# A change to a kernel

A Trainium2 kernel in raw Bass. Each change is traced through the code before it is run; then its result is given, and at the end why.

## The inputs

From the reference program:

~~~python
kernel_name = 'mk_cond_resid_d1_seqx_r2_a332c3'
_drawn_inputs = setup_inputs
def setup_inputs(seed: int=0):
    np.random.seed(seed)
    _w = jnp.asarray
    def _rec_inputs():
        import jax
        import jax.numpy as jnp
        _rk = jax.random.key(seed)
        x = -0.000125 + 0.9999 * jax.random.normal(jax.random.fold_in(_rk, 1), (32, 128, 512), jnp.float32)
        _lenS = 128 - jax.random.randint(jax.random.fold_in(_rk, 7), (32,), 0, max(1, 128 // 4) + 1, jnp.int32)
        _lenS2 = 128 - jax.random.randint(jax.random.fold_in(_rk, 8), (32,), 0, max(1, 128 // 4) + 1, jnp.int32)
        cond_1024 = -0.00493535 + 1.00056 * jax.random.normal(jax.random.fold_in(_rk, 11), (32, 512), jnp.float32)
        return (x, cond_1024)
    x, cond_1024 = _rec_inputs()
    def _L0_cond_setup():
        import jax, jax.numpy as jnp
        import numpy as np
        import math
        D = 512
        H = 512
        key = jax.random.key(seed)
        k1, k2, k3, k4 = jax.random.split(key, 4)
        x = jax.random.normal(k1, (64, 256, D), dtype=jnp.float32)
        h0 = jax.random.normal(k2, (64, H), dtype=jnp.float32)
        Wx = jax.random.normal(k3, (D, 4 * H), dtype=jnp.float32) / math.sqrt(D)
        Wh = jax.random.normal(k4, (H, 4 * H), dtype=jnp.float32) / math.sqrt(H)
        b = jnp.zeros((4 * H,), dtype=jnp.float32)
        return {'x': x, 'h0': h0, 'Wx': Wx, 'Wh': Wh, 'b': b}
    _L0_cond_all = _L0_cond_setup()
    _L0_cond_in = {k: v for k, v in _L0_cond_all.items() if k in ('Wx', 'Wh', 'b')}
    del _L0_cond_all
    return {'x': x, 'cond_1024': cond_1024, 'L0_cond_Wx': _L0_cond_in['Wx'], 'L0_cond_Wh': _L0_cond_in['Wh'], 'L0_cond_b': _L0_cond_in['b']}
def setup_inputs(seed=0):
    import zlib
    import numpy as np
    out = dict(_drawn_inputs(seed))
    spreads = {'L0_cond_b': (0.0, 0.1)}
    factors = {'cond_1024': 3.314}
    for name, (base, spread) in spreads.items():
        noise = np.random.default_rng([zlib.crc32(name.encode()), seed]).standard_normal(out[name].shape)
        drawn = base * np.exp(spread * noise) if base else spread * noise
        out[name] = jnp.asarray(drawn.astype(out[name].dtype))
    for name, factor in factors.items():
        out[name] = (out[name] * factor).astype(out[name].dtype)
    return out
~~~

## The kernel

This version passes the check below. Parts that the changes do not touch are left out, as marked.

~~~python
import concourse.bass as bass
from concourse import mybir
from contextlib import ExitStack
def lstm_residual_kernel(nc: bass.Bass, xT: bass.AP, h0T: bass.AP, wx: bass.AP, wh: bass.AP,
                         bias: bass.AP, out: bass.AP):
    fp32 = mybir.dt.float32
    fp16 = mybir.dt.float16
    i32 = mybir.dt.int32
    ALU = mybir.AluOpType
    ACT = mybir.ActivationFunctionType
    AX = mybir.AxisListType
    RMAX = bass.bass_isa.ReduceOp.max
    P, T, XC = xT.shape
    G = bias.shape[1]
    NS = 4
    B = P // NS
    KC = XC // B
    HS = G // 4
    C = 2
    U = 6
    YS = 6
    H2 = G // 2
    TS = 28
# ... lines 24 to 26 left out
    XB = XC // 2
    SW = 4 * C * XB
    TW = KC // 2 * NS * H2
    AHEAD = 5
    N32 = 7
    NA = 24
    W = NS * G
    XM = 8
    NX = T // XM
    NXA = NA // XM
    PIECE = 1024
    NP = KC * W // PIECE
    XU = 3 * KC
    LAG = 8
    OPEN = 13
    halves = [slice(0, HS // 2), slice(HS // 2, HS)]
    TINY = 2.0 ** -48
    EXPONENT = 0x7F800000
    W_ROOM = [2.0 ** -12, 2.0 ** -14 * W]
    X_ROOM = 2.0 ** -14 * XM * XC
    with ExitStack() as ctx:
        def sb(name, shape, dt=fp32):
            return ctx.enter_context(nc.sbuf_tensor(name, shape, dt))
        def sem(name):
            return ctx.enter_context(nc.semaphore(name))
        w32 = [sb(f"w{n}_32", [P, KC * W]) for n in "xh"]
        w_hi = [sb(f"w{n}_hi", [P, KC * W], fp16) for n in "xh"]
        w_lo = [sb(f"w{n}_lo", [P, KC * W], fp16) for n in "xh"]
        x_all = sb("x_all", [P, T * XC])
        x_hi = sb("x_hi", [P, U * XC], fp16)
        x_lo = sb("x_lo", [P, U * XC], fp16)
        zeros = x_hi
        bias_raw = sb("bias_raw", [P, G])
        x_abs = sb("x_abs", [P, XM * XC], fp16)
        y = sb("y", [P, YS, XC])
        g = sb("g", [P, HS])
        ifo = sb("ifo", [P, 3 * HS])
# ... lines 64 to 66 left out
        oT = sb("oT", [P, KC * B])
        tanhcT = sb("tanhcT", [P, KC * B])
        hT = sb("hT", [P, KC * B])
        hT_hi = sb("hT_hi", [P, KC * B], fp16)
# ... lines 71 to 78 left out
        z = [ctx.enter_context(nc.psum_tensor(f"z{i}", [P, G], fp32)) for i in range(U)]
        w_scale = [scl[:, 0:1], scl[:, 1:2]]
        inv_w = [scl[:, 2:3], scl[:, 3:4]]
        s_x, s_h, s_both, x_scale, h_scale, z_unscale, h_unscale, inv_x = (
            [scl[:, 4 + 8 * r + i:5 + 8 * r + i] for r in range(2)] for i in range(8))
# ... lines 84 to 105 left out
        t_summed = sem("t_summed")
        t_hi_ready = sem("t_hi_ready")
        t_lo_ready = sem("t_lo_ready")
        bias_o_ready = sem("bias_o_ready")
        seeded = sem("seeded")
        z_done = sem("z_done")
        if_ready = sem("if_ready")
        g_ready = sem("g_ready")
        o_ready = sem("o_ready")
        fc_ready = sem("fc_ready")
        ig_ready = sem("ig_ready")
        c_ready = sem("c_ready")
        cT_ready = sem("cT_ready")
        oT_ready = sem("oT_ready")
        tanhc_ready = sem("tanhc_ready")
        hT_ready = sem("hT_ready")
        hi_ready = sem("hi_ready")
        lo_ready = sem("lo_ready")
        y_ready = sem("y_ready")
        xs_hi = sem("xs_hi")
# ... lines 126 to 133 left out
        scales_ready = sem("scales_ready")
        w_hi_ready = [sem("wx_hi_ready"), sem("wh_hi_ready")]
        w_lo_ready = [sem("wx_lo_ready"), sem("wh_lo_ready")]
        xa_hi = w32[0][:, 0:3 * SW // 2].bitcast(fp16)
        xa_lo = w32[0][:, 3 * SW // 2:3 * SW].bitcast(fp16)
        sums = w32[0][:, 3 * SW:3 * SW + SW // 2]
        ev = w32[0][:, 2 * W:2 * W + H2]
        e7 = w32[0][:, 2 * W + H2:2 * W + 2 * H2]
        bias_d = w32[0][:, 2 * W + 2 * H2:2 * W + 3 * H2]
        bias_o = w32[0][:, 2 * W + 3 * H2:2 * W + 3 * H2 + G]
        t16 = w32[1][:, :].bitcast(fp16)
        t_hi = [t16[:, i * TW:(i + 1) * TW] for i in range(4)]
        t_lo = [t16[:, (4 + i) * TW:(5 + i) * TW] for i in range(4)]
        def wx_block(row, part, piece):
            first = (2 * row + piece) * W
            return w32[0][:, first:first + W].rearrange("p (j c) -> p j c", j=NS)[:, :, part * H2:(part + 1) * H2]
        def split_count(t):
            return 1 + (t - N32 + 1) // C
        block = ctx.enter_context(nc.Block())
        @block.sync
        def _(sp):
            def load_x(n):
                sp.dma_start(x_all[:, n * XM * XC:(n + 1) * XM * XC],
                             xT[:, n * XM:(n + 1) * XM, :]).then_inc(x_loaded[n], 16)
            def store(it, u):
                sp.wait_ge(y_ready, it * U + u + C)
                sp.dma_start(out[:, bass.ds(it * U + u, C), :],
                             y[:, u:u + C, :]).then_inc(stored[u // C], 16)
            sp.dma_start(bias_raw[:, :], bias).then_inc(bias_loaded, 16)
            sp.dma_start(x_all[:, 0:AHEAD * XC], xT[:, 0:AHEAD, :]).then_inc(x_first, 16)
            for n in range(2):
                for kc in range(KC):
                    sp.dma_start(w32[n][:, kc * W:(kc + 1) * W], (wx, wh)[n][:, kc, :]).then_inc(w_loaded[n][kc], 16)
                if n == 0:
                    sp.dma_start(hT[:, :], h0T).then_inc(h0_loaded, 16)
            sp.dma_start(x_all[:, AHEAD * XC:XM * XC], xT[:, AHEAD:XM, :]).then_inc(x_loaded[0], 16)
            for n in range(1, NX):
                load_x(n)
            with sp.Fori(1, T // U + 1) as it:
                for u in range(0, U, C):
                    store(it - 1, u)
            for u in range(0, T % U, C):
                store(T // U, u)
            for i in range(YS // C):
                sp.wait_ge(stored[i], 16 * (T // U + (1 if i * C < T % U else 0)))
        @block.tensor
        def _(pe):
            def product_kc(u, stationary, moving, cols, kc, last):
                for j in range(NS):
                    mm = pe.matmul(z[u][j * B:(j + 1) * B, :], stationary[:, cols + kc * B:cols + (kc + 1) * B],
                                   moving[:, kc * W + j * G:kc * W + (j + 1) * G], start=False,
                                   stop=last and kc == KC - 1, skip_group_check=True)
                return mm
            def product(u, stationary, moving, cols, last):
                for kc in range(KC):
                    mm = product_kc(u, stationary, moving, cols, kc, last)
                return mm
            def x_part(t, u, first=0, count=XU):
                if first == 0:
                    pe.wait_ge(seeded, t + 1)
                    pe.wait_ge(xs_lo, split_count(t))
                for i in range(first, first + count):
                    if i < KC:
                        product_kc(u, x_hi, w_hi[0], u * XC, i, False)
                    elif i < 2 * KC:
                        product_kc(u, x_hi, w_lo[0], u * XC, i - KC, False)
                    else:
                        product_kc(u, x_lo, w_hi[0], u * XC, i - 2 * KC, False)
            def h_part(t, u, k):
                for kc in range(KC):
                    if kc % 2 == 0:
                        pe.wait_ge(hi_ready, 2 * (t - N32) + kc // 2 + 1)
                    if kc == 0 and k is not None:
                        pe.wait_ge(c22_added, k)
                    product_kc(u, hT_hi, w_hi[1], 0, kc, False)
                product(u, hT_hi, w_lo[1], 0, False)
                pe.wait_ge(lo_ready, t - N32 + 1)
                product(u, hT_lo, w_hi[1], 0, True).then_inc(z_done, 1)
            def block_product(u, part, first, b_hi, b_lo, terms=(0, 1, 2)):
                for term in terms:
                    a, b = ((xa_hi, b_hi), (xa_hi, b_lo), (xa_lo, b_hi))[term]
                    for i in range(KC // 2):
                        for j in range(NS):
                            mm = pe.matmul(z[u][j * B:(j + 1) * B, part * H2:(part + 1) * H2],
                                           a[:, first + i * B:first + (i + 1) * B], b(i, j), start=False, stop=True,
                                           skip_group_check=True)
                return mm
            def wx_of(tile, row, part):
                def at(i, j):
                    first = (2 * row + i) * W + j * G + part * H2
                    return tile[:, first:first + H2]
                return at
            def t_of(tile):
                return lambda i, j: tile[:, (i * NS + j) * H2:(i * NS + j + 1) * H2]
# ... lines 228 to 230 left out
            def even_block(k, u, begin=True, go_on=True):
                n, o = (u // C + 2) % 3, (u // C + 1) % 3
                if begin:
                    pe.wait_ge(o_seeded, k + 1)
                    pe.wait_ge(xa_lo_ready, 2 * k + 2)
                    block_product(2 * n + 1, 1, n * SW, *b11).then_inc(p1_done, 1)
                if go_on:
                    block_product(2 * o, 0, o * SW + XB, *b21, terms=(2,))
                    pe.wait_ge(v_added, 2 * k)
                    block_product(2 * o + 1, 0, o * SW + 3 * XB, *t4)
                    block_product(2 * o + 1, 1, o * SW + 4 * XB, *t1).then_inc(p5_done, 1)
            def odd_block(k, u, begin=True, go_on=True):
                n, o = (u // C + 2) % 3, (u // C + 1) % 3
                if begin:
                    pe.wait_ge(c11_copied, k + 1)
                    block_product(2 * n + 1, 1, n * SW + 5 * XB, *t2)
                    block_product(2 * n + 1, 0, n * SW + 6 * XB, *t3).then_inc(p7_done, 1)
                    block_product(2 * n, 0, n * SW + XB, *b21, terms=(0, 1))
                if go_on:
                    pe.wait_ge(c12_copied, k)
                    block_product(2 * o, 1, o * SW + 7 * XB, *b22).then_inc(p3_done, 1)
            pe.wait_ge(zeros_set, 1)
            for i in range(U):
                for k in range(OPEN if i == U - 1 else 1):
                    for j in range(NS):
                        mm = pe.matmul(z[i][j * B:(j + 1) * B, :], zeros[:, 0:B], zeros[:, 0:G], start=True, stop=True)
                mm.then_inc(opened, 1)
            pe.wait_ge(x_first, 16)
            for kc in range(KC):
                pe.wait_ge(w_loaded[0][kc], 16)
                for t in range(AHEAD):
                    if kc == 0:
                        pe.wait_ge(seeded, t + 1)
                    product_kc(t, x_all, w32[0], t * XC, kc, False)
            pe.wait_ge(h0_loaded, 16)
            done = XU * N32
            for t in range(LOOP0 * U):
                if t == 0:
                    for kc in range(KC):
                        pe.wait_ge(w_loaded[1][kc], 16)
                        mm = product_kc(0, hT, w32[1], 0, kc, True)
                    mm.then_inc(z_done, 1)
                    pe.wait_ge(x_loaded[0], 16)
                elif t < N32:
                    pe.wait_ge(hT_ready, t)
                    product(t % U, hT, w32[1], 0, True).then_inc(z_done, 1)
                else:
                    if t == N32:
                        pe.wait_ge(w_hi_ready[1], NP)
                        pe.wait_ge(w_lo_ready[1], NP)
                    h_part(t, t % U, t // C - Q0 + 1 if t >= TS and t % C == 1 else None)
                if t + AHEAD < N32:
                    pe.wait_ge(seeded, t + AHEAD + 1)
                    product((t + AHEAD) % U, x_all, w32[0], (t + AHEAD) * XC, False)
                else:
                    if t + AHEAD == N32:
                        pe.wait_ge(w_hi_ready[0], NP)
                        pe.wait_ge(w_lo_ready[0], NP)
                    for i in range(XU if t < LAG else XU - 1 if t < TS - 4 else XU // 3):
                        if done < XU * min(TS, t + AHEAD + 1):
                            x_part(done // XU, done // XU % U, done % XU, 1)
                            done += 1
                if t == TS - 3:
                    pe.wait_ge(t_lo_ready, 8)
                k = t // C + 2 - Q0
                if t % C == 0 and k >= 0:
# ... lines 297 to 315 left out
        def _(act):
            act.wait_ge(zeros_set, 1)
            nc.scalar.activation(warm[:, :], zeros[:, 0:1], ACT.Sigmoid)
            def gates(t, u, unscale):
                act.wait_ge(z_done, t + 1)
                z_if = z[u][:, 0:2 * HS].rearrange("p (a c) -> p a c", a=2)
                ifo_if = ifo[:, 0:2 * HS].rearrange("p (a c) -> p a c", a=2)
                for s in halves:
                    nc.scalar.activation(ifo_if[:, :, s], z_if[:, :, s], ACT.Sigmoid, scale=unscale).then_inc(if_ready, 1)
                    nc.scalar.activation(g[:, s], z[u][:, 3 * HS + s.start:3 * HS + s.stop], ACT.Tanh,
                                         scale=unscale).then_inc(g_ready, 1)
                nc.scalar.activation(ifo[:, 2 * HS:3 * HS], z[u][:, 2 * HS:3 * HS], ACT.Sigmoid,
                                     scale=unscale).then_inc(o_ready, 1)
                for k, s in enumerate(halves):
                    act.wait_ge(cT_ready, 2 * t + k + 1)
                    nc.scalar.activation(tanhcT[:, s], cT[:, s], ACT.Tanh).then_inc(tanhc_ready, 1)
            def seed(u, scale):
                nc.scalar.activation(z[u][:, :], bias_raw[:, :], ACT.Copy, scale=scale).then_inc(seeded, 1)
            def seed_pair(u):
                nc.scalar.activation(z[u][:, :], bias_o[:, :], ACT.Copy, scale=s_both[1]).then_inc(o_seeded, 1)
            def half_of(u, part):
                return z[u][:, part * H2:(part + 1) * H2]
            def after_even(k, u, begin=True, go_on=True):
                n, o = (u // C + 2) % 3, (u // C + 1) % 3
                if begin:
                    act.wait_ge(p1_done, k + 1)
                    nc.scalar.activation(half_of(2 * n, 0), half_of(2 * n + 1, 1), ACT.Copy).then_inc(c11_copied, 1)
                if go_on:
                    act.wait_ge(p5_done, k)
                    nc.scalar.activation(half_of(2 * o, 1), half_of(2 * o + 1, 1), ACT.Copy).then_inc(c12_copied, 1)
            def after_odd(k, u, first=False):
                n = (u // C + 2) % 3
                act.wait_ge(p7_done, k + 1)
                if not first:
                    act.wait_ge(v_added, 2 * k)
                nc.scalar.activation(ev[:, :], half_of(2 * n + 1, 1), ACT.Copy).then_inc(v_copied, 1)
                if not first:
                    act.wait_ge(c22_added, k)
                nc.scalar.activation(e7[:, :], half_of(2 * n + 1, 0), ACT.Copy).then_inc(v_copied, 1)
            def xa_hi_direct(q, k, slot, reuse=True):
                if reuse:
                    act.wait_ge(p3_done, k - 2)
                nc.scalar.activation(xa_hi[:, slot * SW:slot * SW + SW // 2], x_all[:, bass.ds(q * C * XC, C * XC)],
                                     ACT.Copy, scale=x_scale[1]).then_inc(xa_hi_ready, 1)
            def xa_hi_sums(k, slot):
                act.wait_ge(sums_ready, 4 * k + 4)
                nc.scalar.activation(xa_hi[:, slot * SW + SW // 2:(slot + 1) * SW], sums[:, :], ACT.Copy,
                                     scale=x_scale[1]).then_inc(xa_hi_ready, 1)
            def t_half(i, piece):
                s = slice(piece * TW // 2, (piece + 1) * TW // 2)
                src = wx_block(*((0, 1), (0, 0), (1, 1), (1, 0))[i], piece)
                nc.scalar.activation(t_hi[i][:, s].rearrange("p (j c) -> p j c", j=NS), src, ACT.Copy,
                                     scale=w_scale[0]).then_inc(t_hi_ready, 1)
            def x_mean(n):
                if n == 0:
                    act.wait_ge(x_first, 16)
                else:
                    act.wait_ge(x_magn_ready, n)
                act.wait_ge(x_loaded[n], 16)
                nc.scalar.activation(x_abs[:, :], x_all[:, n * XM * XC:(n + 1) * XM * XC], ACT.Abs,
                                     scale=1.0 / (XM * XC), accum_out=x_magn[:, n:n + 1]).then_inc(x_magn_ready, 1)
            act.wait_ge(bias_loaded, 16)
            for i in range(U):
                act.wait_ge(opened, i + 1)
                seed(i, 1.0)
            for kc in range(KC):
                act.wait_ge(w_loaded[1][kc], 16)
                nc.scalar.activation(w_hi[1][:, kc * W:(kc + 1) * W], w32[1][:, kc * W:(kc + 1) * W], ACT.Abs,
                                     scale=1.0 / W, accum_out=w_magn[1][:, kc:kc + 1]).then_inc(wh_magn_ready, 1)
            unscale_reg = act.alloc_register("unscale_reg")
            for t in range(LOOP0 * U):
                if t == N32:
                    act.reg_load(unscale_reg, z_unscale[0][0:1, :].bitcast(i32))
                if t == NA:
                    act.reg_load(unscale_reg, z_unscale[1][0:1, :].bitcast(i32))
                gates(t, t % U, 1.0 if t < N32 else unscale_reg)
                act.wait_ge(o_ready, t + 1)
                if t == 0:
                    for n in range(NXA):
                        x_mean(n)
                    act.wait_ge(wh_magn_ready, KC)
                if 1 <= t < 5:
                    if t == 1:
                        act.wait_ge(w_scale_ready, 2)
                    for p in range(2 * t - 2, 2 * t):
                        s = slice(p * PIECE, (p + 1) * PIECE)
                        nc.scalar.activation(w_hi[1][:, s], w32[1][:, s], ACT.Copy,
                                             scale=w_scale[1]).then_inc(w_hi_ready[1], 1)
                if t + U < N32:
                    seed(t % U, 1.0)
                elif t + U < TS:
                    r = 0 if t + U < NA else 1
                    act.wait_ge(scales_ready, r + 1)
                    seed(t % U, s_both[r])
                if 5 <= t < 12:
                    for n in range(NXA + 2 * (t - 5), min(NXA + 2 * (t - 4), NX)):
                        x_mean(n)
                if 14 <= t < 22:
                    i, piece = (t - 14) % 4, (t - 14) // 4
                    act.wait_ge(t_summed, 8)
                    t_half(i, piece)
                k = t // C + 2 - Q0
# ... lines 418 to 422 left out
                else:
                    if k >= 0:
                        after_odd(k, t % U, first=k == 0)
                    if t + U > TS:
                        if t + U == TS + 1:
                            act.wait_ge(bias_o_ready, 1)
                        seed_pair(t % U)
                    if k + 2 >= 0:
                        xa_hi_direct(k + 2 + Q0, k + 2, (k + 2 + Q0) % 3, reuse=k + 2 >= 3)
            with act.Fori(LOOP0, LOOP1) as it:
                for u in range(U):
                    gates(it * U + u, u, unscale_reg)
                    act.wait_ge(o_ready, it * U + u + 1)
                    k = it * 3 + u // C + 2 - Q0
                    if u % C == 0:
# ... lines 438 to 441 left out
                        seed_pair(u)
                        xa_hi_direct(k + 2 + Q0, k + 2, (u // C + 1) % 3)
            for t in range(LOOP1 * U, T):
                gates(t, t % U, unscale_reg)
                act.wait_ge(o_ready, t + 1)
                k = t // C + 2 - Q0
                if t % C == 0:
# ... lines 449 to 459 left out
        def _(dve):
# ... lines 461 to 463 left out
            count = [0]
            def link(ins):
                count[0] += 1
                ins.then_inc(scalar_done, 1)
                dve.wait_ge(scalar_done, count[0])
            def power(i):
                dve.wait_ge(all_ready, i + 1)
                link(nc.vector.tensor_scalar(pow2[:, i:i + 1], most_all[:, i:i + 1], TINY, None, ALU.max))
                link(nc.vector.tensor_scalar(pow2[:, i:i + 1].bitcast(i32), pow2[:, i:i + 1].bitcast(i32), EXPONENT,
                                             None, ALU.bitwise_and))
            def weight_scale(n):
                power(n)
                link(nc.vector.tensor_scalar(inv_w[n], pow2[:, n:n + 1], W_ROOM[n], None, ALU.mult))
                nc.vector.reciprocal(w_scale[n], inv_w[n]).then_inc(w_scale_ready, 1)
                dve.wait_ge(w_scale_ready, n + 1)
            def split_lo(n, p):
                s = slice(p * PIECE, (p + 1) * PIECE)
                dve.wait_ge(w_hi_ready[n], p + 1)
                nc.vector.scalar_tensor_tensor(out=w_lo[n][:, s], in0=w32[n][:, s], scalar=w_scale[n],
                                               in1=w_hi[n][:, s], op0=ALU.mult,
                                               op1=ALU.subtract).then_inc(w_lo_ready[n], 1)
            def x_most(r):
                dve.wait_ge(x_magn_ready, NXA if r == 0 else NX)
                nc.vector.tensor_reduce(most[:, 2 + r:3 + r], x_magn[:, 0:NXA] if r == 0 else x_magn[:, NXA:NX],
                                        AX.X, ALU.max).then_inc(most_ready, 1)
            def common_scales(r):
                power(2 + r)
                link(nc.vector.tensor_scalar(inv_x[r], pow2[:, 2 + r:3 + r], X_ROOM, None, ALU.mult))
                link(nc.vector.tensor_tensor(s_x[r], inv_x[r], inv_w[0], ALU.mult))
                link(nc.vector.tensor_scalar(s_h[r], inv_w[1], 2.0 ** -15, None, ALU.mult))
                link(nc.vector.tensor_tensor(z_unscale[r], s_x[r], s_h[r], ALU.max))
                link(nc.vector.reciprocal(s_both[r], z_unscale[r]))
                link(nc.vector.tensor_tensor(x_scale[r], s_both[r], inv_w[0], ALU.mult))
                link(nc.vector.tensor_tensor(h_scale[r], s_both[r], inv_w[1], ALU.mult))
                nc.vector.reciprocal(h_unscale[r], h_scale[r]).then_inc(scales_ready, 1)
                dve.wait_ge(scales_ready, r + 1)
            def split_x(t, n, u, r):
                src = x_all[:, bass.ds(t * XC, n * XC)]
                s = slice(u * XC, (u + n) * XC)
                nc.vector.tensor_scalar(x_hi[:, s], src, x_scale[r], None, ALU.mult).then_inc(xs_hi, 1)
                dve.wait_ge(xs_hi, split_count(t))
                nc.vector.scalar_tensor_tensor(out=x_lo[:, s], in0=src, scalar=x_scale[r], in1=x_hi[:, s],
                                               op0=ALU.mult, op1=ALU.subtract).then_inc(xs_lo, 1)
            def cell(t):
                def forget(k):
                    dve.wait_ge(if_ready, 2 * t + k + 1)
                    s = halves[k]
                    nc.vector.tensor_tensor(c[:, s], ifo[:, HS + s.start:HS + s.stop], c[:, s],
                                            ALU.mult).then_inc(fc_ready, 1)
                def let_in(k):
                    dve.wait_ge(g_ready, 2 * t + k + 1)
                    nc.vector.tensor_tensor(ig[:, halves[k]], ifo[:, halves[k]], g[:, halves[k]],
                                            ALU.mult).then_inc(ig_ready, 1)
                def add(k):
                    dve.wait_ge(fc_ready, 2 * t + k + 1)
                    dve.wait_ge(ig_ready, 2 * t + k + 1)
                    nc.vector.tensor_tensor(c[:, halves[k]], c[:, halves[k]], ig[:, halves[k]],
                                            ALU.add).then_inc(c_ready, 1)
                def turn(k):
                    dve.wait_ge(c_ready, 2 * t + k + 1)
                    nc.vector.transpose(cT[:, halves[k]], c[:, halves[k]]).then_inc(cT_ready, 1)
                forget(0)
                let_in(0)
                forget(1)
                add(0)
                let_in(1)
                turn(0)
                add(1)
                dve.wait_ge(o_ready, t + 1)
                nc.vector.transpose(oT[:, :], ifo[:, 2 * HS:3 * HS]).then_inc(oT_ready, 1)
                turn(1)
                dve.wait_ge(oT_ready, t + 1)
            def output(t, it, u, unscale):
                if u % C == 0 and not (isinstance(it, int) and it == 0):
                    dve.wait_ge(stored[u // C], 16 * it)
                dve.wait_ge(hT_ready, t + 1)
                nc.vector.scalar_tensor_tensor(out=y[:, u, :], in0=hT[:, :], scalar=unscale,
                                               in1=x_all[:, bass.ds(t * XC, XC)], op0=ALU.mult,
                                               op1=ALU.add).then_inc(y_ready, 1)
            def plain_h(t):
                dve.wait_ge(tanhc_ready, 2 * t + 2)
                nc.vector.tensor_tensor(hT[:, :], tanhcT[:, :], oT[:, :], ALU.mult).then_inc(hT_ready, 1)
            def scaled_h(t, r):
                for k, s in enumerate(halves):
                    dve.wait_ge(tanhc_ready, 2 * t + k + 1)
                    nc.vector.scalar_tensor_tensor(out=hT_hi[:, s], in0=tanhcT[:, s], scalar=h_scale[r],
                                                   in1=oT[:, s], op0=ALU.mult, op1=ALU.mult).then_inc(hi_ready, 1)
                nc.vector.scalar_tensor_tensor(out=hT[:, :], in0=tanhcT[:, :], scalar=h_scale[r], in1=oT[:, :],
                                               op0=ALU.mult, op1=ALU.mult).then_inc(hT_ready, 1)
                dve.wait_ge(hi_ready, 2 * (t - N32 + 2))
                dve.wait_ge(hT_ready, t + 1)
                nc.vector.tensor_tensor(hT_lo[:, :], hT[:, :], hT_hi[:, :], ALU.subtract).then_inc(lo_ready, 1)
            def t_sum(n):
                piece, i = n // 4, n % 4
                if i == 0:
                    a, b, op = (1, 1), (0, 1), ALU.subtract
                elif i == 1:
                    a, b, op = (0, 1), (0, 0), ALU.subtract
                elif i == 2:
                    a, b, op = (0, 0), (1, 1), ALU.add
                else:
                    a, b, op = (1, 0), (0, 0), ALU.subtract
                if n > 0:
                    dve.wait_ge(t_summed, n)
                nc.vector.tensor_tensor(wx_block(*a, piece), wx_block(*a, piece), wx_block(*b, piece),
                                        op).then_inc(t_summed, 1)
            def t_rest(n):
                i, piece = n % 4, n // 4
                s = slice(piece * TW // 2, (piece + 1) * TW // 2)
                src = wx_block(*((0, 1), (0, 0), (1, 1), (1, 0))[i], piece)
                dve.wait_ge(t_hi_ready, n + 1)
                nc.vector.scalar_tensor_tensor(out=t_lo[i][:, s].rearrange("p (j c) -> p j c", j=NS), in0=src,
                                               scalar=w_scale[0],
                                               in1=t_hi[i][:, s].rearrange("p (j c) -> p j c", j=NS), op0=ALU.mult,
                                               op1=ALU.subtract).then_inc(t_lo_ready, 1)
            def x_sums(q, k, again=True):
                a11, a12, a21, a22 = (x_all[:, bass.ds(q * C * XC + i * XB, XB)] for i in range(4))
                s1, s2, s3, s4 = (sums[:, i * XB:(i + 1) * XB] for i in range(4))
                if again:
                    dve.wait_ge(xa_hi_ready, 2 * k)
                    dve.wait_ge(xa_lo_ready, 2 * k)
                nc.vector.tensor_tensor(s1, a21, a22, ALU.add).then_inc(sums_ready, 1)
                nc.vector.tensor_tensor(s3, a11, a21, ALU.subtract).then_inc(sums_ready, 1)
                dve.wait_ge(sums_ready, 4 * k + 1)
                nc.vector.tensor_tensor(s2, s1, a11, ALU.subtract).then_inc(sums_ready, 1)
                dve.wait_ge(sums_ready, 4 * k + 3)
                nc.vector.tensor_tensor(s4, a12, s2, ALU.subtract).then_inc(sums_ready, 1)
            def xa_rest(q, k, slot):
                dve.wait_ge(xa_hi_ready, 2 * k + 1)
                s = slice(slot * SW, slot * SW + SW // 2)
                nc.vector.scalar_tensor_tensor(out=xa_lo[:, s], in0=x_all[:, bass.ds(q * C * XC, C * XC)],
                                               scalar=x_scale[1], in1=xa_hi[:, s], op0=ALU.mult,
                                               op1=ALU.subtract).then_inc(xa_lo_ready, 1)
                dve.wait_ge(xa_hi_ready, 2 * k + 2)
                s = slice(slot * SW + SW // 2, (slot + 1) * SW)
                nc.vector.scalar_tensor_tensor(out=xa_lo[:, s], in0=sums[:, :], scalar=x_scale[1], in1=xa_hi[:, s],
                                               op0=ALU.mult, op1=ALU.subtract).then_inc(xa_lo_ready, 1)
            def half_of(u, part):
                return z[u][:, part * H2:(part + 1) * H2]
            def after_even(k, u):
                o = (u // C + 1) % 3
                dve.wait_ge(c12_copied, k)
                nc.vector.tensor_tensor(half_of(2 * o + 1, 1), half_of(2 * o + 1, 1), e7[:, :],
                                        ALU.add).then_inc(c22_added, 1)
            def after_odd(k, u):
                n = (u // C + 2) % 3
                dve.wait_ge(v_copied, 2 * k + 2)
                nc.vector.tensor_tensor(half_of(2 * n + 1, 1), half_of(2 * n + 1, 1), bias_d[:, :],
                                        ALU.add).then_inc(v_added, 1)
                nc.vector.tensor_tensor(half_of(2 * n + 1, 0), half_of(2 * n + 1, 0), ev[:, :],
                                        ALU.add).then_inc(v_added, 1)
            def pair_bias():
                link(nc.vector.memset(bias_o[:, 0:H2], 0.0))
                link(nc.vector.tensor_copy(bias_o[:, H2:G], bias_raw[:, 0:H2]))
                link(nc.vector.tensor_tensor(bias_d[:, :], bias_raw[:, H2:G], bias_raw[:, 0:H2], ALU.subtract))
                link(nc.vector.tensor_scalar(bias_d[:, :], bias_d[:, :], s_both[1], None, ALU.mult))
                dve.nop().then_inc(bias_o_ready, 1)
            for kc in range(KC):
                dve.wait_ge(w_loaded[0][kc], 16)
                nc.vector.tensor_reduce(w_magn[0][:, kc:kc + 1], w32[0][:, kc * W:(kc + 1) * W], AX.X, ALU.max,
                                        apply_absolute_value=True).then_inc(wx_magn_ready, 1)
            dve.wait_ge(wx_magn_ready, KC)
            nc.vector.tensor_reduce(most[:, 0:1], w_magn[0][:, :], AX.X, ALU.max).then_inc(most_ready, 1)
            weight_scale(0)
            for p in range(NP):
                s = slice(p * PIECE, (p + 1) * PIECE)
                nc.vector.tensor_scalar(w_hi[0][:, s], w32[0][:, s], w_scale[0], None, ALU.mult).then_inc(w_hi_ready[0], 1)
            for p in range(4):
                split_lo(0, p)
            dve.wait_ge(wh_magn_ready, KC)
            nc.vector.tensor_reduce(most[:, 1:2], w_magn[1][:, :], AX.X, ALU.max).then_inc(most_ready, 1)
            for t in range(LOOP0 * U):
                cell(t)
                r = 0 if t + 1 < NA else 1
                if t + 1 < N32:
                    plain_h(t)
                else:
                    scaled_h(t, r)
                k = t // C + 2 - Q0
                output(t, t // U, t % U, 1.0 if t + 1 < N32 else h_unscale[r])
                if t % C == 0 and k >= 1:
# ... lines 645 to 653 left out
                    common_scales(0)
                    split_x(N32, 1, N32 % U, 0)
                    split_lo(0, 7)
                elif t < 6:
                    for p in range(2 * t - 4, 2 * t - 2):
                        split_lo(1, p)
                elif t < 14:
                    t_sum(t - 6)
                elif 14 < t < 23:
                    t_rest(t - 15)
                    if t == 20:
                        pair_bias()
                if t == 12:
                    x_most(1)
                elif t == 13:
                    common_scales(1)
                if t >= 2 and t % C == 0 and t + U < TS:
                    split_x(t + U, C, t % U, 0 if t + U < NA else 1)
                if t % C == 1 and k + 2 >= 0:
                    x_sums(k + 2 + Q0, k + 2, again=k + 2 > 0)
                elif t % C == 0 and k + 1 >= 0:
                    xa_rest(k + 1 + Q0, k + 1, (k + 1 + Q0) % 3)
            with dve.Fori(LOOP0, LOOP1) as it:
                for u in range(U):
                    t = it * U + u
                    k = it * 3 + u // C + 2 - Q0
                    cell(t)
                    scaled_h(t, 1)
                    output(t, it, u, h_unscale[1])
                    if u % C == 1:
                        after_odd(k, u)
# ... lines 685 to 687 left out
                        xa_rest(k + 1 + Q0, k + 1, u // C % 3)
            for t in range(LOOP1 * U, T):
                k = t // C + 2 - Q0
                cell(t)
                scaled_h(t, 1)
                output(t, t // U, t % U, h_unscale[1])
                if t % C == 0 and t // C + 1 < T // C:
                    after_even(k, t % U)
                elif t % C == 1 and t // C + 2 < T // C:
# ... lines 697 to 702 left out
        def _(pool):
            for i in range(4):
                pool.wait_ge(most_ready, i + 1)
                nc.gpsimd.partition_all_reduce(most_all[:, i:i + 1], most[:, i:i + 1], P, RMAX).then_inc(all_ready, 1)
def kernel(x, cond_1024, L0_cond_Wx, L0_cond_Wh, L0_cond_b):
# ... lines 708 to 712 left out
    B, T, D = x.shape
    NS, HS, KC, P = 4, 128, 4, 128
# ... lines 715 to 726 left out
    args = [nc.dram_tensor(k, v.shape, mb.dt.from_np(v.dtype), kind="ExternalInput").ap() for k, v in arrays.items()]
    args.append(nc.dram_tensor("out_y", (P, T, KC * B), mb.dt.float32, kind="ExternalOutput").ap())
# ... lines 729 to 733 left out
~~~

## The check

Each version is built for the chip and then run in the instruction-level simulator with its race detector on. The run must end, and the outputs must be finite and agree with the reference within bounds. A version can fail by a data race, a semaphore race, a deadlock, NaN or inf, wrong values, a read of memory that it has not written, or a refusal by the build. The simulator fills memory that was never written with NaN and refuses most reads of bytes that still belong to an earlier tile. The race detector takes semaphore waits and drains, with what follows from them, as order. Queue order serves between TensorE's matmuls and transposes, except in the row-tile case below; on another engine it does not order a compute instruction's write after an earlier compute instruction's read, whatever the distance. It also counts as data races, when nothing orders them, two engines on one PSUM bank and 32-partition quadrant, reads included; two matmuls from different row tiles of one tiling mode into one bank and quadrant; and two Pool instructions in which different Q7 cores both read or both write the same 16 partitions, the cores being counted from each operand's start partition. A wait on an engine's compute instruction covers its earlier compute instructions. Most reads of SBUF or PSUM bytes last written under another tensor's name are refused, padding included.

## Change 1, to the kernel above

~~~diff
--- before.py
+++ after.py
@@ -106,12 +106,14 @@
         t_summed = sem("t_summed")
         t_hi_ready = sem("t_hi_ready")
         t_lo_ready = sem("t_lo_ready")
-        bias_o_ready = sem("bias_o_ready")
+        bias_ready = sem("bias_ready")
         seeded = sem("seeded")
         z_done = sem("z_done")
         if_ready = sem("if_ready")
         g_ready = sem("g_ready")
         o_ready = sem("o_ready")
+        os_ready = sem("os_ready")
+        hT_half = sem("hT_half")
         fc_ready = sem("fc_ready")
         ig_ready = sem("ig_ready")
         c_ready = sem("c_ready")
@@ -140,7 +142,7 @@
         ev = w32[0][:, 2 * W:2 * W + H2]
         e7 = w32[0][:, 2 * W + H2:2 * W + 2 * H2]
         bias_d = w32[0][:, 2 * W + 2 * H2:2 * W + 3 * H2]
-        bias_o = w32[0][:, 2 * W + 3 * H2:2 * W + 3 * H2 + G]
+        bias_o = x_abs[:, :].bitcast(fp32)
         t16 = w32[1][:, :].bitcast(fp16)
         t_hi = [t16[:, i * TW:(i + 1) * TW] for i in range(4)]
         t_lo = [t16[:, (4 + i) * TW:(5 + i) * TW] for i in range(4)]
@@ -209,14 +211,14 @@
                 product(u, hT_hi, w_lo[1], 0, False)
                 pe.wait_ge(lo_ready, t - N32 + 1)
                 product(u, hT_lo, w_hi[1], 0, True).then_inc(z_done, 1)
-            def block_product(u, part, first, b_hi, b_lo, terms=(0, 1, 2)):
-                for term in terms:
-                    a, b = ((xa_hi, b_hi), (xa_hi, b_lo), (xa_lo, b_hi))[term]
-                    for i in range(KC // 2):
-                        for j in range(NS):
-                            mm = pe.matmul(z[u][j * B:(j + 1) * B, part * H2:(part + 1) * H2],
-                                           a[:, first + i * B:first + (i + 1) * B], b(i, j), start=False, stop=True,
-                                           skip_group_check=True)
+            def block_product(u, part, first, b_hi, b_lo, begin=0, end=6):
+                for n in range(begin, end):
+                    a, b = ((xa_hi, b_hi), (xa_hi, b_lo), (xa_lo, b_hi))[n // 2]
+                    i = n % 2
+                    for j in range(NS):
+                        mm = pe.matmul(z[u][j * B:(j + 1) * B, part * H2:(part + 1) * H2],
+                                       a[:, first + i * B:first + (i + 1) * B], b(i, j), start=False, stop=True,
+                                       skip_group_check=True)
                 return mm
             def wx_of(tile, row, part):
                 def at(i, j):
@@ -235,7 +237,7 @@
                     pe.wait_ge(xa_lo_ready, 2 * k + 2)
                     block_product(2 * n + 1, 1, n * SW, *b11).then_inc(p1_done, 1)
                 if go_on:
-                    block_product(2 * o, 0, o * SW + XB, *b21, terms=(2,))
+                    block_product(2 * o, 0, o * SW + XB, *b21, begin=3)
                     pe.wait_ge(v_added, 2 * k)
                     block_product(2 * o + 1, 0, o * SW + 3 * XB, *t4)
                     block_product(2 * o + 1, 1, o * SW + 4 * XB, *t1).then_inc(p5_done, 1)
@@ -245,7 +247,7 @@
                     pe.wait_ge(c11_copied, k + 1)
                     block_product(2 * n + 1, 1, n * SW + 5 * XB, *t2)
                     block_product(2 * n + 1, 0, n * SW + 6 * XB, *t3).then_inc(p7_done, 1)
-                    block_product(2 * n, 0, n * SW + XB, *b21, terms=(0, 1))
+                    block_product(2 * n, 0, n * SW + XB, *b21, end=3)
                 if go_on:
                     pe.wait_ge(c12_copied, k)
                     block_product(2 * o, 1, o * SW + 7 * XB, *b22).then_inc(p3_done, 1)
@@ -272,8 +274,11 @@
                     mm.then_inc(z_done, 1)
                     pe.wait_ge(x_loaded[0], 16)
                 elif t < N32:
-                    pe.wait_ge(hT_ready, t)
-                    product(t % U, hT, w32[1], 0, True).then_inc(z_done, 1)
+                    for kc in range(KC):
+                        if kc % 2 == 0:
+                            pe.wait_ge(hT_half if kc == 0 else hT_ready, t)
+                        mm = product_kc(t % U, hT, w32[1], 0, kc, True)
+                    mm.then_inc(z_done, 1)
                 else:
                     if t == N32:
                         pe.wait_ge(w_hi_ready[1], NP)
@@ -316,7 +321,7 @@
         def _(act):
             act.wait_ge(zeros_set, 1)
             nc.scalar.activation(warm[:, :], zeros[:, 0:1], ACT.Sigmoid)
-            def gates(t, u, unscale):
+            def gates(t, u, unscale, scale):
                 act.wait_ge(z_done, t + 1)
                 z_if = z[u][:, 0:2 * HS].rearrange("p (a c) -> p a c", a=2)
                 ifo_if = ifo[:, 0:2 * HS].rearrange("p (a c) -> p a c", a=2)
@@ -326,6 +331,10 @@
                                          scale=unscale).then_inc(g_ready, 1)
                 nc.scalar.activation(ifo[:, 2 * HS:3 * HS], z[u][:, 2 * HS:3 * HS], ACT.Sigmoid,
                                      scale=unscale).then_inc(o_ready, 1)
+                if scale is not None:
+                    act.wait_ge(o_ready, t + 1)
+                    nc.scalar.activation(ifo[:, 2 * HS:3 * HS], ifo[:, 2 * HS:3 * HS], ACT.Copy,
+                                         scale=scale).then_inc(os_ready, 1)
                 for k, s in enumerate(halves):
                     act.wait_ge(cT_ready, 2 * t + k + 1)
                     nc.scalar.activation(tanhcT[:, s], cT[:, s], ACT.Tanh).then_inc(tanhc_ready, 1)
@@ -361,6 +370,9 @@
                 act.wait_ge(sums_ready, 4 * k + 4)
                 nc.scalar.activation(xa_hi[:, slot * SW + SW // 2:(slot + 1) * SW], sums[:, :], ACT.Copy,
                                      scale=x_scale[1]).then_inc(xa_hi_ready, 1)
+            def x_half(t, n, r):
+                nc.scalar.activation(x_hi[:, t % U * XC:(t % U + n) * XC], x_all[:, t * XC:(t + n) * XC], ACT.Copy,
+                                     scale=x_scale[r]).then_inc(xs_hi, 1)
             def t_half(i, piece):
                 s = slice(piece * TW // 2, (piece + 1) * TW // 2)
                 src = wx_block(*((0, 1), (0, 0), (1, 1), (1, 0))[i], piece)
@@ -388,7 +400,10 @@
                     act.reg_load(unscale_reg, z_unscale[0][0:1, :].bitcast(i32))
                 if t == NA:
                     act.reg_load(unscale_reg, z_unscale[1][0:1, :].bitcast(i32))
-                gates(t, t % U, 1.0 if t < N32 else unscale_reg)
+                if t + 1 >= N32:
+                    act.wait_ge(scales_ready, 1 if t + 1 < NA else 2)
+                gates(t, t % U, 1.0 if t < N32 else unscale_reg,
+                      None if t + 1 < N32 else h_scale[0 if t + 1 < NA else 1])
                 act.wait_ge(o_ready, t + 1)
                 if t == 0:
                     for n in range(NXA):
@@ -407,11 +422,15 @@
                     r = 0 if t + U < NA else 1
                     act.wait_ge(scales_ready, r + 1)
                     seed(t % U, s_both[r])
+                if t == 1:
+                    x_half(N32, 1, 0)
+                elif t >= 2 and t % C == 0 and t + U < TS:
+                    x_half(t + U, C, 0 if t + U < NA else 1)
                 if 5 <= t < 12:
                     for n in range(NXA + 2 * (t - 5), min(NXA + 2 * (t - 4), NX)):
                         x_mean(n)
-                if 14 <= t < 22:
-                    i, piece = (t - 14) % 4, (t - 14) // 4
+                if 15 <= t < 23:
+                    i, piece = (t - 15) % 4, (t - 15) // 4
                     act.wait_ge(t_summed, 8)
                     t_half(i, piece)
                 k = t // C + 2 - Q0
@@ -425,13 +444,13 @@
                         after_odd(k, t % U, first=k == 0)
                     if t + U > TS:
                         if t + U == TS + 1:
-                            act.wait_ge(bias_o_ready, 1)
+                            act.wait_ge(bias_ready, 2)
                         seed_pair(t % U)
                     if k + 2 >= 0:
                         xa_hi_direct(k + 2 + Q0, k + 2, (k + 2 + Q0) % 3, reuse=k + 2 >= 3)
             with act.Fori(LOOP0, LOOP1) as it:
                 for u in range(U):
-                    gates(it * U + u, u, unscale_reg)
+                    gates(it * U + u, u, unscale_reg, h_scale[1])
                     act.wait_ge(o_ready, it * U + u + 1)
                     k = it * 3 + u // C + 2 - Q0
                     if u % C == 0:
@@ -442,7 +461,7 @@
                         seed_pair(u)
                         xa_hi_direct(k + 2 + Q0, k + 2, (u // C + 1) % 3)
             for t in range(LOOP1 * U, T):
-                gates(t, t % U, unscale_reg)
+                gates(t, t % U, unscale_reg, h_scale[1] if t + 1 < T else None)
                 act.wait_ge(o_ready, t + 1)
                 k = t // C + 2 - Q0
                 if t % C == 0:
@@ -500,11 +519,10 @@
             def split_x(t, n, u, r):
                 src = x_all[:, bass.ds(t * XC, n * XC)]
                 s = slice(u * XC, (u + n) * XC)
-                nc.vector.tensor_scalar(x_hi[:, s], src, x_scale[r], None, ALU.mult).then_inc(xs_hi, 1)
                 dve.wait_ge(xs_hi, split_count(t))
                 nc.vector.scalar_tensor_tensor(out=x_lo[:, s], in0=src, scalar=x_scale[r], in1=x_hi[:, s],
                                                op0=ALU.mult, op1=ALU.subtract).then_inc(xs_lo, 1)
-            def cell(t):
+            def cell(t, plain=False):
                 def forget(k):
                     dve.wait_ge(if_ready, 2 * t + k + 1)
                     s = halves[k]
@@ -529,10 +547,14 @@
                 let_in(1)
                 turn(0)
                 add(1)
-                dve.wait_ge(o_ready, t + 1)
-                nc.vector.transpose(oT[:, :], ifo[:, 2 * HS:3 * HS]).then_inc(oT_ready, 1)
+                if plain:
+                    dve.wait_ge(o_ready, t + 1)
+                else:
+                    dve.wait_ge(os_ready, t - N32 + 2)
+                src = ifo[:, 2 * HS:3 * HS]
+                nc.vector.transpose(oT[:, halves[0]], src[:, halves[0]]).then_inc(oT_ready, 1)
                 turn(1)
-                dve.wait_ge(oT_ready, t + 1)
+                nc.vector.transpose(oT[:, halves[1]], src[:, halves[1]]).then_inc(oT_ready, 1)
             def output(t, it, u, unscale):
                 if u % C == 0 and not (isinstance(it, int) and it == 0):
                     dve.wait_ge(stored[u // C], 16 * it)
@@ -541,15 +563,17 @@
                                                in1=x_all[:, bass.ds(t * XC, XC)], op0=ALU.mult,
                                                op1=ALU.add).then_inc(y_ready, 1)
             def plain_h(t):
-                dve.wait_ge(tanhc_ready, 2 * t + 2)
-                nc.vector.tensor_tensor(hT[:, :], tanhcT[:, :], oT[:, :], ALU.mult).then_inc(hT_ready, 1)
-            def scaled_h(t, r):
                 for k, s in enumerate(halves):
                     dve.wait_ge(tanhc_ready, 2 * t + k + 1)
-                    nc.vector.scalar_tensor_tensor(out=hT_hi[:, s], in0=tanhcT[:, s], scalar=h_scale[r],
-                                                   in1=oT[:, s], op0=ALU.mult, op1=ALU.mult).then_inc(hi_ready, 1)
-                nc.vector.scalar_tensor_tensor(out=hT[:, :], in0=tanhcT[:, :], scalar=h_scale[r], in1=oT[:, :],
-                                               op0=ALU.mult, op1=ALU.mult).then_inc(hT_ready, 1)
+                    dve.wait_ge(oT_ready, 2 * t + k + 1)
+                    nc.vector.tensor_tensor(hT[:, s], tanhcT[:, s], oT[:, s],
+                                            ALU.mult).then_inc(hT_half if k == 0 else hT_ready, 1)
+            def scaled_h(t):
+                for k, s in enumerate(halves):
+                    dve.wait_ge(tanhc_ready, 2 * t + k + 1)
+                    dve.wait_ge(oT_ready, 2 * t + k + 1)
+                    nc.vector.tensor_tensor(hT_hi[:, s], tanhcT[:, s], oT[:, s], ALU.mult).then_inc(hi_ready, 1)
+                nc.vector.tensor_tensor(hT[:, :], tanhcT[:, :], oT[:, :], ALU.mult).then_inc(hT_ready, 1)
                 dve.wait_ge(hi_ready, 2 * (t - N32 + 2))
                 dve.wait_ge(hT_ready, t + 1)
                 nc.vector.tensor_tensor(hT_lo[:, :], hT[:, :], hT_hi[:, :], ALU.subtract).then_inc(lo_ready, 1)
@@ -613,11 +637,12 @@
                 nc.vector.tensor_tensor(half_of(2 * n + 1, 0), half_of(2 * n + 1, 0), ev[:, :],
                                         ALU.add).then_inc(v_added, 1)
             def pair_bias():
-                link(nc.vector.memset(bias_o[:, 0:H2], 0.0))
-                link(nc.vector.tensor_copy(bias_o[:, H2:G], bias_raw[:, 0:H2]))
+                nc.vector.memset(bias_o[:, 0:H2], 0.0).then_inc(bias_ready, 1)
+                nc.vector.tensor_copy(bias_o[:, H2:G], bias_raw[:, 0:H2]).then_inc(bias_ready, 1)
+            def pair_bias_change():
+                dve.wait_ge(t_lo_ready, 4)
                 link(nc.vector.tensor_tensor(bias_d[:, :], bias_raw[:, H2:G], bias_raw[:, 0:H2], ALU.subtract))
                 link(nc.vector.tensor_scalar(bias_d[:, :], bias_d[:, :], s_both[1], None, ALU.mult))
-                dve.nop().then_inc(bias_o_ready, 1)
             for kc in range(KC):
                 dve.wait_ge(w_loaded[0][kc], 16)
                 nc.vector.tensor_reduce(w_magn[0][:, kc:kc + 1], w32[0][:, kc * W:(kc + 1) * W], AX.X, ALU.max,
@@ -633,12 +658,12 @@
             dve.wait_ge(wh_magn_ready, KC)
             nc.vector.tensor_reduce(most[:, 1:2], w_magn[1][:, :], AX.X, ALU.max).then_inc(most_ready, 1)
             for t in range(LOOP0 * U):
-                cell(t)
+                cell(t, t + 1 < N32)
                 r = 0 if t + 1 < NA else 1
                 if t + 1 < N32:
                     plain_h(t)
                 else:
-                    scaled_h(t, r)
+                    scaled_h(t)
                 k = t // C + 2 - Q0
                 output(t, t // U, t % U, 1.0 if t + 1 < N32 else h_unscale[r])
                 if t % C == 0 and k >= 1:
@@ -654,21 +679,25 @@
                     common_scales(0)
                     split_x(N32, 1, N32 % U, 0)
                     split_lo(0, 7)
-                elif t < 6:
+                if t >= 2 and t % C == 0 and t + U < TS:
+                    split_x(t + U, C, t % U, 0 if t + U < NA else 1)
+                if 2 <= t < 6:
                     for p in range(2 * t - 4, 2 * t - 2):
                         split_lo(1, p)
-                elif t < 14:
+                elif 6 <= t < 12:
                     t_sum(t - 6)
-                elif 14 < t < 23:
-                    t_rest(t - 15)
-                    if t == 20:
-                        pair_bias()
-                if t == 12:
+                elif t == 12:
                     x_most(1)
                 elif t == 13:
                     common_scales(1)
-                if t >= 2 and t % C == 0 and t + U < TS:
-                    split_x(t + U, C, t % U, 0 if t + U < NA else 1)
+                elif 14 <= t < 16:
+                    t_sum(t - 8)
+                elif 16 <= t < 24:
+                    t_rest(t - 16)
+                if t == 15:
+                    pair_bias()
+                elif t == 19:
+                    pair_bias_change()
                 if t % C == 1 and k + 2 >= 0:
                     x_sums(k + 2 + Q0, k + 2, again=k + 2 > 0)
                 elif t % C == 0 and k + 1 >= 0:
@@ -678,7 +707,7 @@
                     t = it * U + u
                     k = it * 3 + u // C + 2 - Q0
                     cell(t)
-                    scaled_h(t, 1)
+                    scaled_h(t)
                     output(t, it, u, h_unscale[1])
                     if u % C == 1:
                         after_odd(k, u)
@@ -688,9 +717,12 @@
                         xa_rest(k + 1 + Q0, k + 1, u // C % 3)
             for t in range(LOOP1 * U, T):
                 k = t // C + 2 - Q0
-                cell(t)
-                scaled_h(t, 1)
-                output(t, t // U, t % U, h_unscale[1])
+                cell(t, t + 1 == T)
+                if t + 1 < T:
+                    scaled_h(t)
+                else:
+                    plain_h(t)
+                output(t, t // U, t % U, h_unscale[1] if t + 1 < T else 1.0)
                 if t % C == 0 and t // C + 1 < T // C:
                     after_even(k, t % U)
                 elif t % C == 1 and t // C + 2 < T // C:
~~~

### Trace

1. Hunks in order.
 - Semaphores: `bias_o_ready` becomes `bias_ready`; `os_ready` and `hT_half` are added.
 - `bias_o` moves from `w32[0]` to `x_abs` seen as fp32.
 - `block_product` takes `begin`/`end` over six units; b21 splits 3+3 instead of 4+2.
 - PE for t < 7 waits `hT_half`, then `hT_ready`.
 - `gates` adds an in-place scaling of o in `ifo`, counted by `os_ready`.
 - `x_half` on ACT now writes `x_hi`; DVE's `split_x` loses that write.
 - `t_half` moves to t = 15..22, `bias_ready` is awaited at 2, and gate calls get `h_scale`.
 - `cell` transposes o in halves, so `oT_ready` gains 2 per step.
 - `plain_h` and `scaled_h` are rewritten; the last step is plain.
 - `pair_bias` is split in two, and the DVE schedule of `t_sum`, `t_rest`, `split_x` is reordered.

2. Sizes. P=128, B=32, XC=128, KC=4, G=512, HS=128, H2=256, W=2048, T=128, XB=64, SW=512, TW=2048, NX=16, NXA=3. Lines 24 to 26 (Q0, LOOP0, LOOP1) are left out; `t + U == TS + 1` and the pair calls suggest Q0=14, and that value is used only for relative times.

3. `bias_o = x_abs[:, :].bitcast(fp32)`: 1024 fp16 give 512 fp32 = G, so the shape fits. Can the memset land on an `x_mean` write? `x_mean` runs on ACT up to t=11 (n=15). DVE's `x_most(1)` at t=12 waits `x_magn_ready` ≥ 16, and `pair_bias` is at t=15. Ordered. `seed_pair` first runs at t=23 behind `act.wait_ge(bias_ready, 2)`, and both halves (0:256, 256:512) are written under the same tensor name by then. The two writes are disjoint, so losing `link` costs nothing.

4. `bias_d` is still columns 4608..4864 of `w32[0]`. That is row 1, piece 0, j=1, part 0: the source of `t_half`/`t_rest` with i=3, piece 0, n=3. `t_rest(3)` is now at t=19, just before `pair_bias_change`, which has `dve.wait_ge(t_lo_ready, 4)`. That covers the DVE read; `t_rest(3)` itself waited `t_hi_ready` 4, covering ACT's read. `s_both[1]` dates from t=13. Closed.

5. Shifted T work. `t_sum` runs n=0..5 at t=6..11 and n=6,7 at t=14,15. ACT at t=15 waits `t_summed` 8. DVE reaches `t_sum(7)` after needing only gates(15), which ACT has issued earlier, so there is no cycle. `t_rest(n)` at 16+n waits `t_hi_ready` n+1 from ACT's 15+n. PE's wait for `t_lo_ready` 8 at t=25 is met by DVE at t=23. The overlays `xa_hi`, `xa_lo`, `sums` occupy columns 0..1792: row 0, piece 0, sources n=0,1, finished at t=17, while the overlays begin at about t=21. ACT's gates(21) go through `cT_ready`, which covers DVE's earlier reads. The overlays `ev` and `e7` come at about t=25, later than n=3.

6. `x_half`. First call t=1: x[7] into slot 1. Do the scales exist? At t=1, 7 < 7 is false, so the seed branch waits `scales_ready` 1 just before. x_all: x_mean(0..2) waited loads 0..2; from t=18, `x_half(24,..)` needs load 3, waited at t=5. Scale r=1 begins at t=18 with `scales_ready` 2 waited by the same seed branch. The zeros alias: ACT waited `opened` up to 6, so PE's reads of zeros are past.
 `xs_hi` counts: t=1 gives 1; t=2 (x 8,9) gives 2 = 1+(8-7+1)//2. `split_x` waits that count, and only ACT increments it.

7. Can `x_half(t+6, 2)` overwrite slots t, t+1 before PE has read them? PE's `done` is 84 at start and grows 12 a step from t=2 to 156 after t=7, then 11: after t=8 it is 167, so step 12 is finished and step 13 is in work. At ACT t=12, `z_done` 13 follows PE iteration 11, done=200, so through x[15]; x[13] is read. At t=20, after iteration 19, done=288, so through x[23]. DVE's own read of that slot was six steps earlier, covered by `cT_ready`. Ordered.

8. Does DVE's earlier `split_x` stall? At t=2 it waits `xs_hi` 2; ACT at t=2 gives it after gates(2), w_hi pieces and the seed, none of which needs DVE work placed behind it. At t=12 it now precedes `x_most(1)`; ACT needs `scales_ready` 2 only at t=18. No cycle. `split_lo(1, p)` still covers p=0..7 at t=2..5.

9. In-place o scaling. ACT waits `o_ready` t+1, then copies `ifo[:, 256:384]` onto itself scaled. Same range, one instruction. First at t=6: `os_ready`=1; DVE waits t-7+2=1. At T-2=126 it waits 121, and ACT has produced 121. At t=127 both sides are plain (`None`, `t + 1 == T`). The r of `h_scale` is 0 if t+1 < 24 on both sides. Is `h_scale` ready at t=6 and t=23? The added wait on `scales_ready` 1 or 2 closes this. Next step's sigmoid into that range follows `z_done`, which follows `hi_ready`/`lo_ready`, hence the transposes.
 The scale is the same on every partition after the all-reduce, so applying it before the transpose equals applying it after. Output's `h_unscale[r]` matches, and 1.0 at t=127.

10. Half transposes: 64 columns are whole 32×32 blocks, as for `cT`. `oT_ready` after step t is 2t+2; waits are 2t+1 and 2t+2. The write of oT at t+1 after reads at t: DVE waited `hT_ready` t+1 in `output`, and that instruction or an earlier one did the reads. A wait covers earlier instructions, so the half-0 product on `hT_half` is covered too, as is output's read of both hT halves.

11. Writing hT half 0 at t after `output(t-1)` reads hT on the same engine: the write waits `tanhc_ready` 2t+1, which follows `cT_ready` 2t+1, set by `turn(0)`, issued after `output(t-1)`. PE's reading of h(t-1) is behind `z_done` t+1. In-place c updates against `turn(1)` stay behind `tanhc_ready` 2t+2.

12. PE for 1 ≤ t < 7: kc 0,1 use hT columns 0..64 = half 0, behind `hT_half` ≥ t; kc 2 waits `hT_ready` ≥ t. plain_h ran t times before. At t=6 `hT_half` is 6. Good.

13. b21 split: units 0..2 are hi·hi (i=0,1) and hi·lo (i=0); 3..5 are the remainder. The total is the same six. The moved unit reads `xa_hi` at o*SW+96, in the slot that `xa_hi_direct` may reuse only after `p3_done`; `p3_done` comes from the odd block's b22 product, which follows this even block. The PSUM bank z[2o], part 0 was already written there by the old last term, so no new partner arises. The callers in 297 to 315 are left out, but they pass only `begin`/`go_on` to the two block functions.

14. Operands: a ScalarE Copy with a [128,1] scale in SBUF is used elsewhere for fp16 output; VectorE products are SBUF only. The fp16-to-fp32 view is the one new kind of access, with an even element count and a 4-byte-multiple size. SBUF does not grow.

15. Weighing: no fault was found. The riskiest new access is ACT's overwriting of `x_hi` slots, closed by `act.wait_ge(z_done, t + 1)` with PE's x work running ahead; next is `bias_o` over `x_abs`, closed by `dve.wait_ge(x_magn_ready, ...NX)`. The forecast is that the version passes.

Verdict before the run: it passes the check (chance of passing: 86 in 100).

### Result

The version passed the check. It also gave the right result on a Trainium2 chip.

## Why change 1 passed

A near version failed with a data race:

~~~text
RaceCondition: Single-core race (core 0)
WRITE(wx_32) without proper synchronization with prior op READ(wx_32) which is DVE instruction #374, but this WRITE is only synchronized with DVE instructions through #371.
[cut]
~~~

From that version to this one:

~~~diff
--- before.py
+++ after.py
@@ -641,4 +641,5 @@
                 nc.vector.tensor_copy(bias_o[:, H2:G], bias_raw[:, 0:H2]).then_inc(bias_ready, 1)
             def pair_bias_change():
+                dve.wait_ge(t_lo_ready, 4)
                 link(nc.vector.tensor_tensor(bias_d[:, :], bias_raw[:, H2:G], bias_raw[:, 0:H2], ALU.subtract))
                 link(nc.vector.tensor_scalar(bias_d[:, :], bias_d[:, :], s_both[1], None, ALU.mult))
~~~

The easiest place to break was in `w32[0]`. `bias_d` is `w32[0]` columns 4608 to 4864. Those bytes are also the row 1, piece 0, part 0 source, j=1, that `t_rest(3)` reads as `in0=src`. The change moves `t_rest(3)` to t=19, directly before `pair_bias_change()` in the same DVE trip, and that function's first compute instruction writes `bias_d`.

Queue order does not help: by the check's rule, on an engine other than TensorE it does not order a write after an earlier read. `dve.wait_ge(t_lo_ready, 4)` does, because the fourth increment comes from `t_rest(3)` itself.

The near version lacks only that line. Its message names a WRITE of `wx_32`, a prior READ by DVE instruction #374, and order only through #371. The message names no source lines, but the added wait stands right before the `bias_d` subtract. After the `hT` product, the last DVE instruction waited for in that trip, come `hT_lo`, the output and `t_rest(3)`, which fits #371 and #374.

In the kernel before the change, `t_rest(3)` ran at t=18 and `pair_bias()` at t=20 after `t_rest(5)`, so the waits of cell 20 on ACT's later work, and the two linked `bias_o` writes, lay between it and the `bias_d` subtract.

`bias_o`, now in `x_abs`, is kept by `x_most(1)` waiting for all 16 `x_magn_ready` counts before t=15.

The trace in hindsight. Step 4 decided it: it found the `bias_d` overlap with n=3 and the wait that closes it, the very line the near version lacks. False: step 14, "The fp16-to-fp32 view is the one new kind of access"; the kernel already views `pow2` through `.bitcast(i32)` and `w32` through `.bitcast(fp16)`, and in-place ACT on `ifo` is new too. Step 12's "plain_h ran t times before" holds for t=1 to 6. Steps 2, 5 and 13 rest on the left-out Q0 and on unprinted callers; the pass settles the doubts there for the simulator, and the chip gave the right result.

To carry over. When rescheduling brings a write on VectorE right behind a read of aliased bytes on the same engine, look for a wait that covers that read or an explicit drain, since the check takes no queue order there.
